# Splitting the background preparation of the layer-1 feed-forward weight pieces into a load stage and a combine-and-store stage, with a new schedule in both phases that host it

A Trainium2 kernel in Tile, reviewed for correctness before it was run.

## The reference

~~~python
import numpy as np
import jax
import jax.numpy as jnp
def _softmax(x, axis=-1):
    return jax.nn.softmax(x, axis=axis)
def _gelu(x):
    return jax.nn.gelu(x, approximate=True)
def _silu(x):
    return jax.nn.silu(x)
def _sigmoid(x):
    return jax.nn.sigmoid(x)
def _layernorm(x, axis=-1, eps=1e-05):
    m = jnp.mean(x, axis=axis, keepdims=True)
    v = jnp.var(x, axis=axis, keepdims=True)
    return (x - m) / jnp.sqrt(v + eps)
def _scatter_add(tgt, idx, src, axis=0):
    return tgt.at[idx].add(src)
def _segment_sum(src, seg, n):
    return jax.ops.segment_sum(src, seg, n)
kernel_name = 'mk_sandwich_d2_jaxref_r4_a6207f'
def setup_inputs(seed: int=0):
    np.random.seed(seed)
    _w = jnp.asarray
    def _L0_attn_setup():
        import jax, jax.numpy as jnp
        import numpy as np
        import math
        EMBED_DIM = 512
        NUM_HEADS = 32
        GROUPS = 4
        HEAD_DIM = EMBED_DIM // NUM_HEADS
        HPG = NUM_HEADS // GROUPS
        key = jax.random.key(seed)
        k_x, k_wq, k_bq, k_wkv, k_bkv = jax.random.split(key, 5)
        B, L = (4, 1024)
        scale = 1.0 / math.sqrt(EMBED_DIM)
        return {'x': jax.random.normal(k_x, (B, L, EMBED_DIM), dtype=jnp.float32), 'Wq': jax.random.normal(k_wq, (EMBED_DIM, EMBED_DIM), dtype=jnp.float32) * scale, 'bq': jax.random.normal(k_bq, (EMBED_DIM,), dtype=jnp.float32) * 0.01, 'Wkv': jax.random.normal(k_wkv, (EMBED_DIM, 2 * HEAD_DIM * GROUPS), dtype=jnp.float32) * scale, 'bkv': jax.random.normal(k_bkv, (2 * HEAD_DIM * GROUPS,), dtype=jnp.float32) * 0.01}
    _L0_attn_in = _L0_attn_setup()
    def _L0_ffn_setup():
        import jax, jax.numpy as jnp
        import numpy as np
        EPS = 1e-08
        def _quantize(w):
            gamma = jnp.mean(jnp.abs(w))
            return jnp.clip(jnp.round(w / (gamma + EPS)), -1.0, 1.0)
        def _bitlinear(x, w):
            return jnp.matmul(x, _quantize(w).T)
        key = jax.random.key(seed)
        k1, k2, k3, k4 = jax.random.split(key, 4)
        d, h = (512, 1408)
        x = jax.random.normal(k1, (4, 512, d), dtype=jnp.float32)
        w1 = jax.random.normal(k2, (h, d), dtype=jnp.float32)
        w2 = jax.random.normal(k3, (h, d), dtype=jnp.float32)
        w3 = jax.random.normal(k4, (d, h), dtype=jnp.float32)
        return {'x': x, 'w1': w1, 'w2': w2, 'w3': w3}
    _L0_ffn_in = _L0_ffn_setup()
    def _L1_attn_setup():
        import jax, jax.numpy as jnp
        import numpy as np
        import math
        D_MODEL = 512
        N_HEADS = 16
        N_KV_HEADS = 4
        MAX_SEQ_LEN = 512
        ROPE_THETA = 10000.0
        DK = D_MODEL // N_HEADS
        B, T = (2, 512)
        def rope_tables(T, dk, theta, dtype=jnp.float32):
            pairs = jnp.arange(dk // 2, dtype=dtype)
            freqs = 1.0 / theta ** (2.0 * pairs / dk)
            pos = jnp.arange(T, dtype=dtype)
            angles = pos[:, None] * freqs[None, :]
            return (jnp.cos(angles), jnp.sin(angles))
        def apply_rope(t, cos, sin):
            te = t[..., 0::2]
            to = t[..., 1::2]
            oe = te * cos - to * sin
            oo = te * sin + to * cos
            return jnp.stack([oe, oo], axis=-1).reshape(t.shape)
        key = jax.random.key(seed)
        k1, k2, k3, k4 = jax.random.split(key, 4)
        s = 1.0 / math.sqrt(D_MODEL)
        x = jax.random.normal(k1, (B, T, D_MODEL), dtype=jnp.float32)
        q_w = jax.random.normal(k2, (D_MODEL, D_MODEL), dtype=jnp.float32) * s
        kv_w = jax.random.normal(k3, (2 * N_KV_HEADS * DK, D_MODEL), dtype=jnp.float32) * s
        c_w = jax.random.normal(k4, (D_MODEL, D_MODEL), dtype=jnp.float32) * s
        return {'x': x, 'q_w': q_w, 'kv_w': kv_w, 'c_w': c_w}
    _L1_attn_in = _L1_attn_setup()
    def _L1_ffn_setup():
        import jax, jax.numpy as jnp
        import numpy as np
        def _sparsify_2to4(h):
            B, S, I = h.shape
            g = h.reshape(B, S, I // 4, 4)
            a = jnp.abs(g)
            _, idx = jax.lax.top_k(a, 2)
            pos = jnp.arange(4)
            mask = (pos == idx[..., 0:1]) | (pos == idx[..., 1:2])
            return (g * mask.astype(g.dtype)).reshape(B, S, I)
        key = jax.random.key(seed)
        k1, k2, k3, k4 = jax.random.split(key, 4)
        B, S, H, I = (4, 512, 512, 2048)
        x = jax.random.normal(k1, (B, S, H), dtype=jnp.float32)
        w_gate = jax.random.normal(k2, (H, I), dtype=jnp.float32) / np.sqrt(H)
        w_up = jax.random.normal(k3, (H, I), dtype=jnp.float32) / np.sqrt(H)
        w_down = jax.random.normal(k4, (I, H), dtype=jnp.float32) / np.sqrt(I)
        return {'x': x, 'w_gate': w_gate, 'w_up': w_up, 'w_down': w_down}
    _L1_ffn_in = _L1_ffn_setup()
    _d = {'L0_attn_x': _L0_attn_in['x'], 'L0_attn_Wq': _L0_attn_in['Wq'], 'L0_attn_bq': _L0_attn_in['bq'], 'L0_attn_Wkv': _L0_attn_in['Wkv'], 'L0_attn_bkv': _L0_attn_in['bkv'], 'L0_ffn_w1': _L0_ffn_in['w1'], 'L0_ffn_w2': _L0_ffn_in['w2'], 'L0_ffn_w3': _L0_ffn_in['w3'], 'L1_attn_q_w': _L1_attn_in['q_w'], 'L1_attn_kv_w': _L1_attn_in['kv_w'], 'L1_attn_c_w': _L1_attn_in['c_w'], 'L1_ffn_w_gate': _L1_ffn_in['w_gate'], 'L1_ffn_w_up': _L1_ffn_in['w_up'], 'L1_ffn_w_down': _L1_ffn_in['w_down']}
    _x0 = _d['L0_attn_x']
    _d['L0_attn_x'] = jax.random.normal(jax.random.fold_in(jax.random.key(seed), 1), (2, 1024, 512), dtype=_x0.dtype)
    del _x0
    return _d
def reference(L0_attn_x, L0_attn_Wq, L0_attn_bq, L0_attn_Wkv, L0_attn_bkv, L0_ffn_w1, L0_ffn_w2, L0_ffn_w3, L1_attn_q_w, L1_attn_kv_w, L1_attn_c_w, L1_ffn_w_gate, L1_ffn_w_up, L1_ffn_w_down):
    def _L0_attn_ref(x, Wq, bq, Wkv, bkv):
        import jax, jax.numpy as jnp
        import numpy as np
        import math
        EMBED_DIM = 512
        NUM_HEADS = 32
        GROUPS = 4
        HEAD_DIM = EMBED_DIM // NUM_HEADS
        HPG = NUM_HEADS // GROUPS
        B, L, _ = x.shape
        q = (x @ Wq + bq).reshape(B, L, GROUPS, HPG, HEAD_DIM)
        kv = (x @ Wkv + bkv).reshape(B, L, GROUPS, 2, HEAD_DIM)
        k, v = (kv[:, :, :, 0], kv[:, :, :, 1])
        scores = jnp.einsum('blghd,blgd->blgh', q, k)[..., None] / math.sqrt(HEAD_DIM)
        attn = jax.nn.softmax(scores, axis=-1)
        out = attn * v[:, :, :, None, :]
        return out.reshape(B, L, EMBED_DIM)
    def _L0_ffn_ref(x, w1, w2, w3):
        import jax, jax.numpy as jnp
        import numpy as np
        EPS = 1e-08
        def _quantize(w):
            gamma = jnp.mean(jnp.abs(w))
            return jnp.clip(jnp.round(w / (gamma + EPS)), -1.0, 1.0)
        def _bitlinear(x, w):
            return jnp.matmul(x, _quantize(w).T)
        x1 = _bitlinear(x, w1)
        x2 = _bitlinear(x, w2)
        hidden = jax.nn.sigmoid(x1) * x2
        return _bitlinear(hidden, w3)
    def _L1_attn_ref(x, q_w, kv_w, c_w):
        import jax, jax.numpy as jnp
        import numpy as np
        import math
        D_MODEL = 512
        N_HEADS = 16
        N_KV_HEADS = 4
        MAX_SEQ_LEN = 512
        ROPE_THETA = 10000.0
        DK = D_MODEL // N_HEADS
        B, T = (2, 512)
        def rope_tables(T, dk, theta, dtype=jnp.float32):
            pairs = jnp.arange(dk // 2, dtype=dtype)
            freqs = 1.0 / theta ** (2.0 * pairs / dk)
            pos = jnp.arange(T, dtype=dtype)
            angles = pos[:, None] * freqs[None, :]
            return (jnp.cos(angles), jnp.sin(angles))
        def apply_rope(t, cos, sin):
            te = t[..., 0::2]
            to = t[..., 1::2]
            oe = te * cos - to * sin
            oo = te * sin + to * cos
            return jnp.stack([oe, oo], axis=-1).reshape(t.shape)
        Bx, Tx, _ = x.shape
        H, HKV, dk = (N_HEADS, N_KV_HEADS, DK)
        rep = H // HKV
        q = x @ q_w.T
        kv = x @ kv_w.T
        k, v = jnp.split(kv, 2, axis=-1)
        q = q.reshape(Bx, Tx, H, dk).transpose(0, 2, 1, 3)
        k = k.reshape(Bx, Tx, HKV, dk).transpose(0, 2, 1, 3)
        v = v.reshape(Bx, Tx, HKV, dk).transpose(0, 2, 1, 3)
        cos, sin = rope_tables(Tx, dk, ROPE_THETA, x.dtype)
        q = apply_rope(q, cos, sin)
        k = apply_rope(k, cos, sin)
        k_ctx = jnp.repeat(k, rep, axis=1)
        v_ctx = jnp.repeat(v, rep, axis=1)
        logits = jnp.einsum('bhqd,bhkd->bhqk', q, k_ctx) / math.sqrt(dk)
        row = jnp.arange(Tx)
        mask = jnp.where(row[None, :] > row[:, None], -jnp.inf, 0.0).astype(x.dtype)
        logits = logits + mask[None, None]
        probs = jax.nn.softmax(logits, axis=-1)
        out = jnp.einsum('bhqk,bhkd->bhqd', probs, v_ctx)
        out = out.transpose(0, 2, 1, 3).reshape(Bx, Tx, D_MODEL)
        return out @ c_w.T
    def _L1_ffn_ref(x, w_gate, w_up, w_down):
        import jax, jax.numpy as jnp
        import numpy as np
        def _sparsify_2to4(h):
            B, S, I = h.shape
            g = h.reshape(B, S, I // 4, 4)
            a = jnp.abs(g)
            _, idx = jax.lax.top_k(a, 2)
            pos = jnp.arange(4)
            mask = (pos == idx[..., 0:1]) | (pos == idx[..., 1:2])
            return (g * mask.astype(g.dtype)).reshape(B, S, I)
        h = jax.nn.silu(jnp.einsum('bsh,hi->bsi', x, w_gate)) * jnp.einsum('bsh,hi->bsi', x, w_up)
        h_sparse = _sparsify_2to4(h)
        return jnp.einsum('bsi,ih->bsh', h_sparse, w_down)
    x = L0_attn_x
    x = x + _layernorm(_L0_attn_ref(_layernorm(x, axis=-1), L0_attn_Wq, L0_attn_bq, L0_attn_Wkv, L0_attn_bkv), axis=-1)
    x = x + _layernorm(_L0_ffn_ref(_layernorm(x, axis=-1), L0_ffn_w1, L0_ffn_w2, L0_ffn_w3), axis=-1)
    x = x + _layernorm(_L1_attn_ref(_layernorm(x, axis=-1), L1_attn_q_w, L1_attn_kv_w, L1_attn_c_w), axis=-1)
    x = x + _layernorm(_L1_ffn_ref(_layernorm(x, axis=-1), L1_ffn_w_gate, L1_ffn_w_up, L1_ffn_w_down), axis=-1)
    return x
_drawn_inputs = setup_inputs
def setup_inputs(seed=0):
    import zlib
    import numpy as np
    out = dict(_drawn_inputs(seed))
    spreads = {}
    factors = {}
    for name, (base, spread) in spreads.items():
        noise = np.random.default_rng([zlib.crc32(name.encode()), seed]).standard_normal(out[name].shape)
        drawn = base * np.exp(spread * noise) if base else spread * noise
        out[name] = jnp.asarray(drawn.astype(out[name].dtype))
    for name, factor in factors.items():
        out[name] = (out[name] * factor).astype(out[name].dtype)
    return out
~~~

## The kernel before

This version passed the check below.

Parts that the change does not touch are left out, as marked.

~~~python
import math
from contextlib import ExitStack
import concourse.bass as bass
import concourse.tile as tile
from concourse import mybir
from concourse.masks import make_causal_mask, make_identity
from concourse._compat import with_exitstack
F32 = mybir.dt.float32
BF16 = mybir.dt.bfloat16
F32R = mybir.dt.float32r
I32 = mybir.dt.int32
AF = mybir.ActivationFunctionType
ALU = mybir.AluOpType
AX = mybir.AxisListType
PSUM = bass.MemoryType.PSUM
P = 128
GT = 4
EPS_LN = 1e-5
@with_exitstack
def two_layer_sandwich(
    ctx: ExitStack,
    tc: tile.TileContext,
# ... lines 23 to 41 left out
):
    nc = tc.nc
    B, T, D = x.shape
    NT = B * T // P
    NG = NT // GT
    TB = T // P
    DC = D // P
    GW = GT * P
    H0 = f0_w1.shape[1]
    HC = H0 // P
    NS = f1_wd.shape[0]
    FF = NS * 4 * P
    xf = x.flatten_outer_dims().rearrange("(t p) d -> p t d", p=P)
    of = out.flatten_outer_dims().rearrange("(t p) d -> p t d", p=P)
    keep = ctx.enter_context(tc.tile_pool(name="keep", bufs=1))
    ps = ctx.enter_context(tc.tile_pool(name="ps", bufs=4, space=PSUM))
    n_o, n_ring = [0], [0]
    def ps_a(name):
        return ps.tile([P, 512], F32, tag="a", name=name)
    def ps_v(name):
        return ps.tile([P, 512], F32, tag="v", name=name, bufs=1)
    def ps_o(name):
# ... lines 64 to 66 left out
        return ps.tile([P, 512], F32, tag="o", name=name, bufs=3)
    def ring(name, dtype=F32, shape=(P, 512)):
        n_ring[0] += 1
        if (n_ring[0] - 1) % 7 % 2:
            return ps.tile(list(shape), dtype, tag="o", name=name, bufs=3)
        return ps.tile(list(shape), dtype, tag="a", name=name)
    def ring8(name):
# ... lines 74 to 77 left out
        if k % 2:
            return ps.tile([P, 512], F32, tag="o", name=name, bufs=3)
        return ps_a(name)
    bank = [ps_a]
    ident = keep.tile([P, P], F32, tag="ident", name="ident")
    make_identity(nc, ident)
    ones = keep.tile([P, P], F32, tag="ones", name="ones")
    nc.gpsimd.memset(ones, 1.0)
    eps_t = keep.tile([P, 1], F32, tag="eps", name="eps_t")
    nc.gpsimd.memset(eps_t, EPS_LN)
    warm = keep.tile([P, 1], F32, tag="warm", name="warm")
    nc.scalar.activation(warm, eps_t, AF.Sqrt)
    x_sb = keep.tile([P, NT, D], F32, tag="x", name="x_sb")
    aw_stack, l0_stack, p0_stack = ExitStack(), ExitStack(), ExitStack()
    p0 = p0_stack.enter_context(tc.tile_pool(name="p0", bufs=1, side="right"))
    w0 = l0_stack.enter_context(tc.tile_pool(name="w0", bufs=1))
    s0 = l0_stack.enter_context(tc.tile_pool(name="s0", bufs=2))
    wq0 = p0.tile([P, DC, D], F32, tag="wq0", name="wq0")
    nc.scalar.dma_start(out=wq0, in_=a0_wq.rearrange("(c p) f -> p c f", p=P))
    wkv0 = p0.tile([P, DC, P], F32, tag="wkv0", name="wkv0")
    nc.scalar.dma_start(out=wkv0, in_=a0_wkv.rearrange("(c p) f -> p c f", p=P))
    w1 = w0.tile([P, DC, H0], F32R, tag="w1", name="w1")
    w2 = w0.tile([P, DC, H0], F32R, tag="w2", name="w2")
    w3 = w0.tile([P, HC, D], F32R, tag="w3", name="w3")
    def big(name, dtype):
        return s0.tile([P, DC * H0], dtype, tag="raw", name=name)
    def load_x(t0, t1):
        for t in range(t0, t1):
            nc.sync.dma_start(out=x_sb[:, t, :], in_=xf[:, t, :])
    def load_w(src, name):
# ... lines 108 to 117 left out
    bias = p0.tile([64, D + P], F32R, tag="bias", name="bias")
    ones_r = p0.tile([64, P], F32R, tag="ones_r", name="ones_r")
    braw = s0.tile([P, 2 * GW], F32, tag="hl", name="braw", bufs=4)[:64, : D + P]
    bhi = s0.tile([P, 2 * GW], F32R, tag="hl", name="bhi", bufs=4)[:64, : D + P]
    nc.gpsimd.memset(braw, 0.0)
    for row in (0, 32):
        nc.sync.dma_start(out=braw[row : row + 1, :D], in_=a0_bq.unsqueeze(0))
        nc.sync.dma_start(out=braw[row : row + 1, D:], in_=a0_bkv.unsqueeze(0))
    nc.gpsimd.tensor_copy(ones_r, ones[:64, :])
    nc.gpsimd.tensor_copy(bhi, braw)
    nc.gpsimd.tensor_tensor(bias, braw, bhi.bitcast(F32), ALU.subtract)
    nc.gpsimd.tensor_copy(bias[0:1, :], braw[0:1, :])
    raw1 = load_w(f0_w1, "w1")
    load_x(GT, 2 * GT)
    raw2 = load_w(f0_w2, "w2")
    load_x(2 * GT, NT)
    def ln_stats(pool, srcs, name, roots=True):
        n = len(srcs)
        st = pool.tile([P, n, 6], F32, tag=f"st{n}", name=f"st_{name}")
        mv = pool.tile([P, n, 2], F32, tag=f"mv{n}", name=f"mv_{name}", bufs=4)
        rs = pool.tile([P, n], F32, tag=f"rs{n}", name=f"rs_{name}", bufs=4)
# ... lines 139 to 141 left out
        if roots:
            nc.scalar.activation(rs, mv[:, :, 1], AF.Sqrt, bias=eps_t)
            nc.vector.reciprocal(rs, rs)
            return mv, rs
        return mv, inverse_root(pool, mv, n, name, rs)
    def inverse_root(pool, mv, n, name, rs=None):
        if rs is None:
            rs = pool.tile([P, n], F32, tag=f"rs{n}", name=f"rs_{name}", bufs=4)
        v = pool.tile([P, 2, n], F32, tag=f"nv{n}", name=f"nv_{name}", bufs=1)
        y = pool.tile([P, n], I32, tag=f"ny{n}", name=f"ny_{name}", bufs=1)
# ... lines 152 to 160 left out
    def ln_apply(dst, src, mv, rs, k):
        nc.vector.tensor_scalar(
            dst, src, mv[:, k, 0:1], rs[:, k : k + 1], ALU.subtract, ALU.mult
        )
    def minus_mean(pool, mv, rs, n):
        nb = pool.tile([P, n], F32, tag=f"nb{n}", name=f"nb{n}", bufs=4)
# ... lines 167 to 171 left out
    def ln_residual(pool, src, t, name):
        mv, rs = ln_stats(pool, [src], name)
        tmp = pool.tile([P, D], F32, tag="tmp", name=f"tmp_{name}")
        ln_apply(tmp, src, mv, rs, 0)
        nc.gpsimd.tensor_tensor(x_sb[:, t, :], x_sb[:, t, :], tmp, ALU.add)
    NGRP, HPG, HD = 4, 8, 16
    NA = NGRP * HPG
# ... lines 179 to 186 left out
    def l0_pre(t):
        xn = s0.tile([P, D], F32, tag="xn", name=f"xna_{t}")
        ln_apply(xn, x_sb[:, t, :], *ln0.pop(t))
        pt = ps_o(f"pt_a0_{t}")
        transpose4(xn, pt)
        xTs[t] = p0.tile([P, DC, P], F32, tag="xT", name=f"xT_{t}", bufs=2)
        nc.scalar.copy(xTs[t].rearrange("p c t -> p (c t)"), pt)
    def l0_post(t):
        xT = xTs.pop(t)
        pq, pkv = ps_a(f"pq0_{t}"), ps_a(f"pkv0_{t}")
        for pa, c0, n, w in ((pq, 0, D, wq0), (pkv, D, P, wkv0)):
            for c in range(DC):
                nc.tensor.matmul(pa[:, :n], xT[:, c, :], w[:, c, :], start=(c == 0), stop=False)
            nc.tensor.matmul(pa[:, :n], ones_r, bias[:, c0 : c0 + n], start=False, stop=True)
        kv = p0.tile([P, NGRP, 2, HD], F32, tag="kv", name=f"kv_{t}", bufs=NT - GT)
        nc.scalar.copy(kv.rearrange("p g s d -> p (g s d)"), pkv[:, :P])
        qk = p0.tile([P, NGRP, HPG, HD], F32, tag="qk", name=f"qk_{t}", bufs=2)
# ... lines 204 to 208 left out
        if k == 0:
            scs[g] = p0.tile([P, GT * NA, 1], F32, tag="sc", name=f"sc_{g}", bufs=NG)
# ... lines 211 to 215 left out
    def l0_softmax(g):
        sc = scs.pop(g)
        mx = p0.tile([P, GT * NA], F32, tag="mx", name=f"mx_{g}", bufs=1)
        nc.vector.tensor_reduce(mx, sc, AX.X, ALU.max)
        at = p0.tile([P, GT * NA, 1], F32, tag="at", name=f"at_{g}", bufs=1)
        nc.vector.tensor_tensor(at, sc, mx.unsqueeze(2), ALU.subtract)
        nc.scalar.activation(at, at, AF.Exp, scale=1.0 / math.sqrt(HD))
        sm = p0.tile([P, GT * NA], F32, tag="mx", name=f"sm_{g}", bufs=1)
# ... lines 224 to 227 left out
    def l0_values(g, at):
        x = Half()
        x.ao = []
        for k in range(GT):
            ao = p0.tile([P, D], F32, tag="ao", name=f"ao_{g}_{k}", bufs=GT)
            nc.vector.tensor_tensor(
                ao.rearrange("p (g h d) -> p g h d", g=NGRP, h=HPG),
                at[:, k * NA : (k + 1) * NA, :]
                .rearrange("p (g h) o -> p g h o", g=NGRP).to_broadcast(full),
                kvs.pop(GT * g + k)[:, :, 1, :].unsqueeze(2).to_broadcast(full),
                ALU.mult,
            )
            x.ao.append(ao)
        x.mv, x.rs = ln_stats(s0, x.ao, f"ao_{g}")
        return x
    def l0_add(g, x):
        for k in range(GT):
            ln_apply(x.ao[k], x.ao[k], x.mv, x.rs, k)
            xt = x_sb[:, GT * g + k, :]
            nc.gpsimd.tensor_tensor(xt, xt, x.ao[k], ALU.add)
    class Half:
        pass
    NQC = H0
    def junk_tile(name):
        return s0.tile([P, 2, GW], F32, tag="hl", name=name, bufs=4).rearrange("p s t -> p (s t)").bitcast(BF16)
    def quant_sums(raw, name):
        part = s0.tile([P, DC], F32, tag="part", name=f"part_{name}")
# ... lines 255 to 260 left out
    def quant_limits(part, name, pt):
        nc.tensor.matmul(pt[:, :DC], ones, part, start=True, stop=True)
        tot = s0.tile([P, 1], F32, tag="tot", name=f"tot_{name}")
        nc.vector.tensor_reduce(tot, pt[:, :DC], AX.X, ALU.add)
        th = s0.tile([P, 2], F32, tag="th", name=f"th_{name}", bufs=3)
# ... lines 266 to 269 left out
    def quant_apply(wt, raw, th, c):
# ... lines 271 to 273 left out
        nc.vector.scalar_tensor_tensor(
            wt.rearrange("p c f -> p (c f)")[:, c * NQC : (c + 1) * NQC],
            w, th[:, 0:1], neg, ALU.is_gt, ALU.subtract,
        )
    def l0_xT_stats(g):
# ... lines 279 to 284 left out
    def l0_xT_norm(x, k):
        x.n[k] = s0.tile([P, D], F32, tag="xn", name=f"xnf_{x.g}_{k}")
        ln_apply(x.n[k], x_sb[:, GT * x.g + k, :], x.mv, x.rs, k)
    def l0_xT(x, ks, pts):
        for k, pt in zip(ks, pts):
            transpose4(x.n.pop(k), pt)
        for k, pt in zip(ks, pts):
            src = pt.rearrange("p (c t) -> p c t", c=DC)
            cols = slice(k * P, (k + 1) * P)
            nc.scalar.copy(x.T[:, 0, :, cols], src)
            nc.vector.tensor_tensor(
                x.T[:, 1, :, cols], src, x.T[:, 0, :, cols].bitcast(F32), ALU.subtract
            )
    def l0_hidden(g, hc, xT):
# ... lines 299 to 307 left out
        h = s0.tile([P, GW], F32, tag="h", name=f"h0_{g}_{hc}")
        nc.scalar.activation(h, p1, AF.Sigmoid)
        nc.vector.tensor_tensor(h, h, p2, ALU.mult)
        hl = s0.tile([P, 2, GW], F32R, tag="hl", name=f"hl0_{g}_{hc}", bufs=4)
        nc.scalar.copy(hl[:, 0, :], h)
        nc.gpsimd.tensor_tensor(hl[:, 1, :], h, hl[:, 0, :].bitcast(F32), ALU.subtract)
        return hl
    pos0 = {}
    def l0_out(g, hc, hl):
# ... lines 317 to 324 left out
        if hc == HC - 1:
            po = pos0.pop(g)
            last = g == NG - 1
            pool = aw if last else s0
            mv, rs = ln_stats(pool, po, f"f0o_{g}")
            if last:
                nb = minus_mean(aw, mv, rs, GT)
            for k in range(GT):
                tmp = pool.tile([P, D], F32, tag="xn", name=f"tmp_{g}_{k}", bufs=2)
# ... lines 334 to 338 left out
                    ln_apply(tmp, po[k], mv, rs, k)
                xt = x_sb[:, GT * g + k, :]
                nc.gpsimd.tensor_tensor(xt, xt, tmp, ALU.add)
    NU = FF // (2 * P)
    HW = GW // 2
    dw = ctx.enter_context(tc.tile_pool(name="dw", bufs=2 * NU, space=bass.MemoryType.DRAM))
    kept, kept_down, pieces = {}, {}, []
    def left_piece(pool, tag, bufs, n, i):
        w = pool.tile([P, 8, 2, P], F32, tag=tag, name=f"wl_{n}_{i}", bufs=bufs)
        nc.sync.dma_start(
            out=w[:, 0:4].rearrange("p b c m -> p (b c m)"), in_=(f1_wg, f1_wu)[i][n]
        )
        a11, a12, a22, a21, s1_, s2_, s4_ = (w[:, k] for k in range(7))
        nc.gpsimd.tensor_tensor(s1_, a21, a22, ALU.add)
        nc.gpsimd.tensor_tensor(s2_, s1_, a11, ALU.subtract)
        nc.gpsimd.tensor_tensor(a21, a11, a21, ALU.subtract)
        nc.gpsimd.tensor_tensor(s4_, a12, s2_, ALU.subtract)
        kept[n, i] = dw.tile([P, 4, 2, P], F32, tag="kept", name=f"kept_{n}_{i}")
        nc.gpsimd.dma_start(out=kept[n, i], in_=w[:, 3:7])
    def right_piece(pool, tag, bufs, S, j):
        w = pool.tile([P, 8, HW], F32, tag=tag, name=f"wr_{S}_{j}", bufs=bufs)
        nc.sync.dma_start(
            out=w[:, 0:4], in_=f1_wd[S].rearrange("p (b j d) -> p b j d", b=4, j=2)[:, :, j, :]
        )
        b11, b21, b22, b12, t1, t2, t4 = (w[:, k] for k in range(7))
        nc.gpsimd.tensor_tensor(t1, b12, b11, ALU.subtract)
        nc.gpsimd.tensor_tensor(t2, b22, t1, ALU.subtract)
        nc.gpsimd.tensor_tensor(b12, b22, b12, ALU.subtract)
        nc.gpsimd.tensor_tensor(t4, b21, t2, ALU.subtract)
        if j == 0:
            kept_down[S] = dw.tile([P, 4, 2, HW], F32, tag="keptd", name=f"keptd_{S}", bufs=NS)
        nc.gpsimd.dma_start(out=kept_down[S][:, :, j, :], in_=w[:, 3:7])
    pieces += [(left_piece, n, i) for n in range(NU) for i in range(2)]
    pieces += [(right_piece, S, j) for S in range(NS) for j in range(2)]
    def next_piece(pool, tag, bufs):
        if pieces:
            f, a, b = pieces.pop(0)
            f(pool, tag, bufs, a, b)
    NH, NKV, DK = 16, 4, 32
    REP = NH // NKV
    QK = D + NKV * DK
    NQ = T // GW
    dq = ctx.enter_context(
        tc.tile_pool(name="dq", bufs=B * NQ, space=bass.MemoryType.DRAM)
    )
    def transposed(src, pt, n=4):
        for c in range(n):
            nc.tensor.transpose(pt[:, c * P : (c + 1) * P], src[:, c * P : (c + 1) * P], ident)
    class Batch:
        pass
# ... lines 389 to 407 left out
    def project_parts(st, i, on_act=False):
# ... lines 409 to 412 left out
        def first():
            if ig == 0:
                st.d[G] = dq.tile([2, P, NKV + 1, GW], F32, tag="dq", name=f"dq_{nm}")
                pool = aw if st.b == 0 else s1
                st.v[G] = pool.tile([P, GT, NKV * DK], F32, tag="v", name=f"v_{nm}", bufs=NQ)
                if G not in st.ln:
                    a1_stats(st, G)
            mv, rs, nb = st.ln[G]
            xn = aw.tile([P, D], F32, tag="xn", name=f"xn1_{nm}", bufs=2)
# ... lines 422 to 430 left out
            h.xT = aw.tile([P, DC, P], F32, tag="xT", name=f"xT1_{nm}", bufs=2)
            nc.scalar.copy(h.xT.rearrange("p c t -> p (c t)"), pt)
        def second():
# ... lines 434 to 445 left out
            h.ra = aw.tile([P, NH + NKV, DK], F32, tag="ra", name=f"ra_{nm}", bufs=2)
            rbs = [
                aw.tile([P, NKV, DK], F32, tag="rbk", name=f"rbk_{nm}"),
                aw.tile([P, D], F32, tag="xn", name=f"rbq_{nm}", bufs=2)
# ... lines 450 to 453 left out
            ):
# ... lines 455 to 460 left out
                for par in range(2):
# ... lines 462 to 464 left out
                    )
                nc.gpsimd.tensor_tensor(ra_h, ra_h, rb_h, ALU.add)
        def third():
            pq, pk = bank[0](f"pqT_{nm}"), bank[0](f"pkT_{nm}")
# ... lines 469 to 471 left out
            hi, lo = [
                aw.tile([P, NKV + 1, P], F32R, tag=f"hl{n}", name=f"hl{n}_{nm}") for n in range(2)
            ]
            for pt, c0, c1 in ((pk, NKV, NKV + 1), (pq, 0, NKV)):
                src = pt[:, : (c1 - c0) * P].rearrange("p (c t) -> p c t", t=P)
                nc.scalar.copy(hi[:, c0:c1, :], src)
                nc.vector.tensor_tensor(
                    lo[:, c0:c1, :], src, hi[:, c0:c1, :].bitcast(F32), ALU.subtract
                )
            for n, half in enumerate((hi, lo)):
                nc.sync.dma_start(out=st.d[G][n, :, :, cols], in_=half.bitcast(F32))
        return [first, second, third]
    with tc.manual_schedule(engines={mybir.EngineType.PE}):
# ... lines 485 to 547 left out
        def outs(n):
            for _ in range(n):
                l0_out(*pend.pop(0))
        for g in range(NG):
            nxt = None
            for hc in range(HC):
                pend.append((g, hc, l0_hidden(g, hc, xs.T)))
                if g == 0 and hc == 0:
                    for c in range(DC):
                        quant_apply(w3, raw3, th3, c)
                if g == NG - 1 and hc == HC - 1:
                    parts[GT][1]()
                    parts[GT + 1][0]()
                    parts[GT + 1][1]()
                if hc == HC - 1:
                    outs(2)
                elif hc != 2 and (g > 0 or hc > 2):
                    outs(1)
                if g + 1 < NG:
                    if hc == 2:
                        at = l0_softmax(g + 1)
# ... lines 569 to 583 left out
                        parts = [project_parts(batch(0), i, on_act=i > GT + 1) for i in range(TB)]
                    if 1 <= hc <= 2 * GT:
                        if hc % 2:
                            parts[hc // 2][0]()
                            if hc > 1:
                                parts[hc // 2 - 1][2]()
                        else:
                            parts[hc // 2 - 1][1]()
                    elif hc == 2 * GT + 1:
                        parts[GT - 1][2]()
                        done[0] = GT
                        parts[GT][0]()
                if (g, hc) < (NG - 2, 4):
                    if hc % 2 == 1 or (g, hc) == (NG - 2, 0):
                        next_piece(p0, "wq0", 1)
                if g == NG - 2 and hc == 4:
                    p0_stack.close()
                    aw = aw_stack.enter_context(tc.tile_pool(name="aw", bufs=1, side="right"))
                    wq1 = aw.tile([P, DC, D], F32, tag="wq1", name="wq1")
                    wkv1 = aw.tile([P, DC, 256], F32, tag="wkv1", name="wkv1")
                    nc.sync.dma_start(out=wq1, in_=a1_wq.rearrange("(c p) f -> p c f", p=P))
                    nc.sync.dma_start(out=wkv1, in_=a1_wkv.rearrange("(c p) f -> p c f", p=P))
                    cos_t = aw.tile([P, TB, 32], F32, tag="cos", name="cos_t")
                    sin_t = aw.tile([P, TB, 32], F32, tag="sin", name="sin_t")
                    nc.sync.dma_start(out=cos_t, in_=rope_cos.rearrange("(t p) f -> p t f", p=P))
                    nc.sync.dma_start(out=sin_t, in_=rope_sin.rearrange("(t p) f -> p t f", p=P))
                    cosq_t = aw.tile([P, TB, 32], F32, tag="cosq", name="cosq_t")
                    sinq_t = aw.tile([P, TB, 32], F32, tag="sinq", name="sinq_t")
# ... lines 612 to 617 left out
    wc_pool = at_stack.enter_context(tc.tile_pool(name="wc", bufs=1))
    s1 = at_stack.enter_context(tc.tile_pool(name="s1", bufs=2))
    wc1 = wc_pool.tile([P, DC, D], F32, tag="wc1", name="wc1")
    nc.sync.dma_start(out=wc1, in_=a1_wc.rearrange("(c p) f -> p c f", p=P))
    identb = wc_pool.tile([P, P], BF16, tag="identb", name="identb")
    nc.vector.tensor_copy(identb, ident)
    cmaskb = wc_pool.tile([P, P], BF16, tag="cmaskb", name="cmaskb")
    cmask = s1.tile([P, D], F32, tag="xn", name="cmask", bufs=1)[:, :P]
    make_causal_mask(nc, cmask, mask_val=-3.0e38)
    nc.vector.tensor_copy(cmaskb, cmask)
    onesb = wc_pool.tile([P, P], BF16, tag="onesb", name="onesb")
    nc.gpsimd.memset(onesb, 1.0)
    pms = []
    for k in range(2):
        pm = wc_pool.tile([P, GT, REP, DK], BF16, tag=f"pm{k}", name=f"pm{k}")
        nc.gpsimd.memset(pm, 0.0)
        pms.append(pm)
    n_pm = 0
    def in_pieces(m, name):
# ... lines 637 to 639 left out
        r1 = s1.tile([P, GT, REP], F32, tag="r1", name=f"r1_{name}")
        nc.vector.tensor_copy(pm[:, :, :, 0], m)
        nc.vector.tensor_tensor(r1, m, pm[:, :, :, 0], ALU.subtract)
        nc.vector.tensor_copy(pm[:, :, :, 1], r1)
        nc.vector.tensor_tensor(pm[:, :, :, 2], r1, pm[:, :, :, 1], ALU.subtract)
        return pm
    def pieces_T(pm, name):
# ... lines 647 to 649 left out
        mT = s1.tile([P, GW], BF16, tag="mT", name=f"mT_{name}")
        nc.scalar.copy(mT, pt.rearrange("p i t -> p (i t)"))
        return mT
    def load_q(tk):
        tk.q = s1.tile([P, REP, GW], F32, tag="q4", name=f"q4_{tk.nm}", bufs=4)
# ... lines 655 to 657 left out
    def load_k(st, G):
        st.k[G] = s1.tile([P, NKV, GW], F32, tag="k4", name=f"k4_{st.b}_{G}", bufs=3)
# ... lines 660 to 662 left out
    def score_step(tk, ii, ch, heads):
# ... lines 664 to 667 left out
        for r in heads:
# ... lines 669 to 681 left out
            junk = s1.tile(
# ... lines 683 to 688 left out
    def minus_log(v, m, name):
        def tmp(tag, dtype=F32):
            return s1.tile([P, GT, REP], dtype, tag=tag, name=f"{tag}_{name}", bufs=1)
# ... lines 692 to 701 left out
        nc.vector.reciprocal(z, z)
        nc.vector.scalar_tensor_tensor(z, fr, R2, z, ALU.subtract, ALU.mult)
        nc.vector.tensor_tensor(z2, z, z, ALU.mult)
        nc.vector.tensor_scalar(p, z2, 1.0 / 9.0, 1.0 / 7.0, ALU.mult, ALU.add)
# ... lines 706 to 712 left out
    def shifts(tk):
        m, sm = tk.mx[:, :, :, 0], tk.sm[:, :, :, 0]
        if tk.Q > 0:
            n = tk.Q + 1
            m = s1.tile([P, GT, REP], F32, tag="mfin", name=f"mfin_{tk.nm}")
            nc.vector.tensor_reduce(m, tk.mx[:, :, :, :n], AX.X, ALU.min)
            d = s1.tile([P, GT, REP, n], F32, tag="md", name=f"md_{tk.nm}")
            nc.vector.tensor_tensor(
                d, m.unsqueeze(3).to_broadcast([P, GT, REP, n]), tk.mx[:, :, :, :n], ALU.subtract
            )
            nc.scalar.activation(d, d, AF.Exp)
            nc.vector.tensor_tensor(d, d, tk.sm[:, :, :, :n], ALU.mult)
            sm = s1.tile([P, GT, REP], F32, tag="sfin", name=f"sfin_{tk.nm}")
# ... lines 726 to 729 left out
    def prob_step(tk, j):
# ... lines 731 to 745 left out
        for pr in range(2):
            p = s1.tile([P, 2, GW], F32, tag="pT", name=f"pT_{tk.nm}_{j}_{pr}", bufs=4)
            for e in range(2):
                nc.scalar.activation(p[:, e, c0:], pas[2 * pr + e][:, c0:], AF.Exp)
            if jj >= 0:
                nc.gpsimd.affine_select(
                    out=p[:, :, c0 : c0 + P], in_=p[:, :, c0 : c0 + P],
                    compare_op=ALU.is_ge, fill=0.0, base=0,
# ... lines 754 to 756 left out
    def value_step(tk, j):
# ... lines 758 to 768 left out
        if j == last:
            if g == 0:
                st.oT[tk.Q] = s1.tile([P, NKV, GW], F32, tag="oT", name=f"oT_{tk.nm}", bufs=1)
            nc.vector.tensor_copy(st.oT[tk.Q][:, g, :], tk.po)
    def output_parts(st, Q):
        def part(ii):
# ... lines 775 to 783 left out
            tmp = s1.tile([P, D], F32, tag="xn", name=f"tmpy_{nm}", bufs=1)
            ln_apply(tmp, py, mv, rs, 0)
            nc.gpsimd.tensor_tensor(xt, xt, tmp, ALU.add)
        return [lambda ii=ii: part(ii) for ii in range(GT)]
    tw = aw_stack.enter_context(tc.tile_pool(name="tw", bufs=1, side="right"))
    tasks = []
    for b in range(B):
        for Q in range(NQ):
            for g in range(NKV):
                tk = Task()
                tk.b, tk.Q, tk.g, tk.n, tk.nm = b, Q, g, len(tasks), f"{b}_{Q}_{g}"
                tk.pT = {}
                tasks.append(tk)
    due = {}
    def later(step, parts, apart=1):
        for k, f in enumerate(parts):
            due.setdefault(step + k * apart, []).append(f)
    w1a = None
    derived = {}
    def load_unit(n):
        derived[n] = []
        for i, src in enumerate((f1_wg, f1_wu)):
            pool = w1b if n % 3 == 2 else w1a
            w = pool.tile(
                [P, 7, 2, P], F32, tag="w7", name=f"w7_{n}_{i}", bufs=2 if n % 3 == 2 else 4
# ... lines 809 to 811 left out
            )
            nc.sync.dma_start(out=w[:, 3:7], in_=kept[n % NU, i])
            derived[n].append([w[:, k] for k in range(7)])
    def sides(xT, xd):
        b11, b12 = xT[:, 0:2, :HW], xT[:, 0:2, HW:]
        b21, b22 = xT[:, 2:4, :HW], xT[:, 2:4, HW:]
        nc.vector.tensor_tensor(xd[:, 0], b12, b11, ALU.subtract)
        nc.vector.tensor_tensor(xd[:, 1], b22, xd[:, 0], ALU.subtract)
        nc.vector.tensor_tensor(b12, b22, b12, ALU.subtract)
        nc.vector.tensor_tensor(xd[:, 2], b21, xd[:, 1], ALU.subtract)
        return (b11, b21, b22, xd[:, 0], xd[:, 1], b12, xd[:, 2])
    loaded = [0]
    def finish(b, i):
# ... lines 825 to 835 left out
    with tc.manual_schedule(engines={mybir.EngineType.PE}):
# ... lines 837 to 847 left out
        def scores_up_to(n, step, between=lambda: None):
            nonlocal pos
            while pos < min(n, len(s_steps)):
                tk, ii, ch = s_steps[pos]
                if ii == 0 and ch == 0:
                    load_upto(tk.n + 2)
                    assert loaded[0] > tk.n
                    tk.mx = s1.tile([P, GT, REP, NQ], F32, tag="mxs", name=f"mxs_{tk.nm}", bufs=3)
                    tk.sm = s1.tile([P, GT, REP, NQ], F32, tag="sms", name=f"sms_{tk.nm}", bufs=3)
# ... lines 857 to 860 left out
                if pos == s_end[tk.n]:
                    shifts(tk)
                    later(first[tk.n] - 1, [lambda tk=tk: maxima_T(tk)])
        RATE = 4.0 / 3.0
        def wanted(step):
# ... lines 866 to 888 left out
        scores_up_to(wanted(-1), -1)
        for f in due.pop(-1):
            f()
        n1 = first[NQ * NKV]
        begins = [(1, i, 4 + i * (n1 - 20) // TB) for i in range(TB)]
        for b, i, at in begins:
            hold = []
            def begin(b=b, i=i, hold=hold):
                hold.extend(project_parts(batch(b), i))
                hold[0]()
            def end(b=b, i=i, hold=hold):
                hold[2]()
                finish(b, i)
            later(at, [begin, lambda hold=hold: hold[1](), end])
        for k in range(len(pieces)):
            later(5 + 5 * k, [lambda: next_piece(tw, "w8", 2)])
        assert 5 * len(pieces) < len(t_steps) - 3 * GT * NQ
        f1_first = Task()
        def f1_begin():
            nonlocal w1a
            aw_stack.close()
            w1a = ctx.enter_context(tc.tile_pool(name="w1a", bufs=1, side="right"))
            load_unit(0)
            load_unit(1)
            f1_first.xT = w1a.tile([P, DC, GW], F32, tag="xT", name="xTg1_0")
            f1_first.xd = w1a.tile([P, 3, 2, HW], F32, tag="xd", name="xdg1_0")
            f1_first.mv, f1_first.rs = ln_stats(s1, [x_sb[:, k, :] for k in range(GT)], "f1_0", roots=False)
        def f1_tile(k):
            xn = s1.tile([P, D], F32, tag="xn", name=f"xnf1_{k}", bufs=1)
# ... lines 918 to 924 left out
            if k == GT - 1:
                f1_first.B = sides(f1_first.xT, f1_first.xd)
        later(len(t_steps) - 3 * GT * NQ, [f1_begin])
        for k in range(GT):
            later(len(t_steps) - GT * NQ + k, [lambda k=k: f1_tile(k)])
        prev = []
        def values(step):
            if len(prev) < 2 and step < len(t_steps):
                return
            ptk, pj = prev.pop(0)
            value_step(ptk, pj)
            if pj == GT * ptk.Q + GT - 1 and ptk.g == NKV - 1:
                later(step + 1, output_parts(ptk.st, ptk.Q))
        for step, (tk, j) in enumerate(t_steps):
            prob_step(tk, j)
            prev.append((tk, j))
            waiting = [lambda: values(step)]
            def between():
                while waiting:
                    waiting.pop()()
            scores_up_to(wanted(step), step, between)
            between()
            for f in due.pop(step, []):
                f()
        values(len(t_steps))
        while due:
            step = min(due)
            for f in due.pop(step):
                f()
    at_stack.close()
    w1b = ctx.enter_context(tc.tile_pool(name="w1b", bufs=1))
    s2 = ctx.enter_context(tc.tile_pool(name="s2", bufs=2))
    down = {}
    def load_down(g, S):
        w = w1b.tile([P, 7, 2, HW], F32, tag="wd7", name=f"wd7_{g}_{S}", bufs=2)
        nc.sync.dma_start(
            out=w[:, 0:3].rearrange("p b j d -> p (b j d)"), in_=f1_wd[S][:, : 3 * D]
        )
        nc.sync.dma_start(out=w[:, 3:7], in_=kept_down[S])
        down[g, S] = [w[:, k] for k in range(7)]
    chain, slots = [], [0]
# ... lines 966 to 969 left out
    def choose(all=False):
        share = sum(w for w, _ in chain) / max(1, slots[0])
        slots[0] -= 1
        while chain and (all or share > 0.2):
            w, f = chain.pop(0)
            f()
            share -= w
# ... lines 977 to 984 left out
    def f1_unit(u, nm, B, w, h, ab, then):
        b11, b21, b22, t1, t2, t3, t4 = B
        gate = w1a.tile([P, 2, GW], F32, tag="gate", name=f"gate_{nm}", bufs=2)
        p5 = w1a.tile([P, 2, HW], F32, tag="p5", name=f"p5_{nm}", bufs=1)
# ... lines 989 to 997 left out
        for i in range(2):
            product(pb[i], w[i][0], b11, first=True)
            nc.scalar.copy(dst[i][:, 0, :HW], pb[i])
            product(pc[i], w[i][4], t1, first=True)
            nc.scalar.copy(p5[:, i, :], pc[i])
            if i == 0 and prior:
# ... lines 1004 to 1007 left out
        for i in range(2):
            product(pb[i], w[i][5], t2)
            nc.scalar.copy(dst[i][:, 0, HW:], pb[i])
            product(pa[i], w[i][1], b21, first=True)
            add(dst[i][:, 0, :HW], pa[i])
        if prior:
            prior.size()
        choose()
        for i in range(2):
            product(pb[i], w[i][3], t3)
            nc.scalar.copy(dst[i][:, 1, HW:], pb[i])
            product(pc[i], w[i][6], b22)
            add(dst[i][:, 0, HW:], pc[i])
            add(dst[i][:, 1, HW:], p5[:, i, :])
        choose()
        for i in range(2):
            product(pb[i], w[i][2], t4)
            nc.scalar.copy(dst[i][:, 1, :HW], pb[i])
        me = last[0] = Task()
        me.sigmoid = lambda: nc.scalar.activation(au, gate, AF.Sigmoid)
        def multiply():
            nc.vector.tensor_tensor(gate, gate, au, ALU.mult)
# ... lines 1030 to 1035 left out
    def f1_hidden(g, S, B, then):
        pool = w1a if S == 0 else s2
        h = pool.tile([P, 4, GW], F32, tag=f"h{S}", name=f"h1_{g}_{S}", bufs=1)
        ab = s2.tile([P, 4, GW], F32, tag="ab", name=f"ab_{g}_{S}", bufs=1)
        for u in range(2):
            n = NU * g + 2 * S + u
            if n + 2 < NU * NG:
                load_unit(n + 2)
            if S < 2 and u == 1:
                load_down(g, S)
            f1_unit(u, f"{g}_{S}_{u}", B, derived.pop(n), h, ab, then)
        return h
    def choice(nm, h, ab):
        ops = []
        def op2(us, *a):
            ops.append((us, lambda: nc.vector.tensor_tensor(*a)))
        g1 = s2.tile([P, 3, GW], BF16, tag="g1", name=f"g1_{nm}", bufs=1)
        g2 = s2.tile([P, 2, GW], BF16, tag="g2", name=f"g2_{nm}", bufs=1)
        g3 = s2.tile([P, GW], BF16, tag="g3", name=f"g3_{nm}", bufs=1)
# ... lines 1055 to 1057 left out
        sa = s2.tile([P, 2, GW], BF16, tag="sa", name=f"sa_{nm}", bufs=1)
        sb = s2.tile([P, 2, GW], BF16, tag="sb", name=f"sb_{nm}", bufs=1)
        op2(0.7, sa, g1[:, 0:2, :], g2, ALU.add)
        op2(0.7, sb, g1[:, 1:3, :], g2, ALU.add)
        op2(0.4, sa[:, 0, :], sa[:, 0, :], g3, ALU.add)
        op2(0.4, sa[:, 1, :], sa[:, 1, :], g1[:, 0, :], ALU.subtract)
        op2(0.4, sb[:, 0, :], g1[:, 2, :], sb[:, 0, :], ALU.subtract)
        op2(0.4, sb[:, 1, :], sb[:, 1, :], g3, ALU.add)
        for j, (s, lim, op) in enumerate((
            (sa[:, 0, :], 2.0, ALU.is_ge), (sa[:, 1, :], 1.0, ALU.is_ge),
            (sb[:, 0, :], 0.0, ALU.is_ge), (sb[:, 1, :], 1.0, ALU.is_le),
        )):
            ops.append((0.7, lambda j=j, s=s, lim=lim, op=op: nc.vector.scalar_tensor_tensor(
                h[:, j, :], s, lim, h[:, j, :], op, ALU.mult
            )))
        return ops
    sums = {}
    def token_sums(g, S, h):
        x = s2.tile([P, 3, 2, HW], F32, tag="hx", name=f"hx_{g}_{S}")
        a11, a12 = h[:, 0:2, :HW], h[:, 2:4, :HW]
        a21, a22 = h[:, 0:2, HW:], h[:, 2:4, HW:]
        sums[S] = (a11, a12, a22, a21, x[:, 0], x[:, 1], x[:, 2])
        return [
            (0.7, lambda a=a: nc.vector.tensor_tensor(*a)) for a in (
                (x[:, 0], a21, a22, ALU.add), (x[:, 1], x[:, 0], a11, ALU.subtract),
                (a21, a11, a21, ALU.subtract), (x[:, 2], a12, x[:, 1], ALU.subtract),
            )
        ]
# ... lines 1086 to 1088 left out
    def f1_down(g, S, k, acc):
        a11, a12, a22, s3_, s1_, s2_, s4_ = sums[S]
        b11, b21, b22, t3, t1, t2, t4 = down[g, S]
        pairs = ((a11, b11), (s1_, t1), (a12, b21), (s2_, t2), (s4_, b22), (s3_, t3), (a22, t4))
        for m, (a, b) in enumerate(pairs):
            for j in range(2):
# ... lines 1095 to 1100 left out
    def f1_collect(nm, acc):
        o = s2.tile([P, 2, GW], F32, tag="xo", name=f"o_{nm}")
        p15 = s2.tile([P, 2, HW], F32, tag="p15", name=f"p15_{nm}", bufs=1)
        e = s2.tile([P, 2, HW], F32, tag="e", name=f"e_{nm}", bufs=1)
# ... lines 1105 to 1120 left out
    def norm_items(srcs, nm, use):
        n = len(srcs)
        st = s2.tile([P, n, 6], F32, tag=f"st{n}", name=f"st_{nm}")
        mv = s2.tile([P, n, 2], F32, tag=f"mv{n}", name=f"mv_{nm}", bufs=4)
        def one(k):
            nc.vector.bn_stats(out=st[:, k, :], in_=srcs[k])
            nc.vector.bn_aggr(out=mv[:, k, :], in_=st[:, k, :])
        return [(0.9, lambda k=k: one(k)) for k in range(n)] + [
            (2.8, lambda: use(mv, inverse_root(s2, mv, n, nm)))
        ]
    def f1_store(g, k, collected, late, final):
        o, finish_o = collected
        def add_x(i, mv, rs):
            t = GT * g + k + 2 * i
            ln_apply(o[:, i, :], o[:, i, :], mv, rs, i)
            nc.gpsimd.tensor_tensor(x_sb[:, t, :], x_sb[:, t, :], o[:, i, :], ALU.add)
            nc.gpsimd.dma_start(out=of[:, t, :], in_=x_sb[:, t, :])
        def use(mv, rs):
            for i in range(2):
                add_x(i, mv, rs)
        if final:
            for i in range(2):
                t = GT * g + k + 2 * i
                mv, rs = ln_stats(s2, [o[:, i, :]], f"f1_{g}_{k}_{i}")
                if i == 0:
# ... lines 1146 to 1149 left out
                    finish_o()
                    eng, queue = nc.gpsimd, nc.gpsimd
                else:
                    ln_apply(o[:, 1, :], o[:, 1, :], mv, rs, 0)
# ... lines 1154 to 1159 left out
        if late:
            fill(items, 4)
        elif g == NG - 1:
            use(*ln_stats(s2, [o[:, i, :] for i in range(2)], f"f1_{g}_{k}"))
        else:
            run(items)
    def f1_norm(g):
        tiles = [x_sb[:, GT * g + k, :] for k in range(GT)]
        pairs = [
            s2.tile([P, 2, D], F32, tag="xo", name=f"xnf1_{g}_{k}") for k in range(GT // 2)
# ... lines 1170 to 1179 left out
        return xns, norm_items(tiles, f"f1n_{g}", use), [
            (0.0, lambda k=k: scale(k)) for k in range(GT)
        ]
    def f1_xT(g, xns):
        xT = w1a.tile([P, DC, GW], F32, tag="xT", name=f"xTg1_{g}")
        xd = w1a.tile([P, 3, 2, HW], F32, tag="xd", name=f"xdg1_{g}")
# ... lines 1186 to 1192 left out
    B = f1_first.B
    E = mybir.EngineType
    with tc.manual_schedule(engines={E.PE, E.Activation, E.DVE, E.SP, E.Pool}):
        for g in range(NG):
            more = g + 1 < NG
            hs = []
            for S in range(NS):
                def then(ops, S=S):
                    if S == 0:
                        return ops + token_sums(g, 0, hs[0])
                    if S == 1 and more:
                        return ops + norm
# ... lines 1205 to 1220 left out
            if more:
                B = sides(xT, xd)
# ... lines 1223 to 1238 left out
):
# ... lines 1240 to 1285 left out
    for name, a in ins.items():
        arrays[f"in_{name}"] = a
        args.append(
            nc.dram_tensor(f"in_{name}", a.shape, mybir.dt.from_np(a.dtype), kind="ExternalInput").ap()
        )
    shape = tuple(np.shape(L0_attn_x))
    args.append(nc.dram_tensor("out", shape, F32, kind="ExternalOutput").ap())
# ... lines 1293 to 1297 left out
~~~

## The change

The 24 weight pieces of the last feed-forward block are prepared while earlier layers run: each is loaded, four GpSimd sums are formed, and the results go to DRAM tiles for later. The change separates the load (`begin_piece`) from the sums and the store (`end_piece`), with a FIFO `begun` between them. The load is issued ahead of the sums, so GpSimd should find its data already in SBUF. In layer 0 a piece begins on even `hc` and ends one trip later; in the attention phase it begins three steps before it ends.

~~~diff
--- before.py
+++ after.py
@@ -347,34 +347,38 @@
         w = pool.tile([P, 8, 2, P], F32, tag=tag, name=f"wl_{n}_{i}", bufs=bufs)
         nc.sync.dma_start(
             out=w[:, 0:4].rearrange("p b c m -> p (b c m)"), in_=(f1_wg, f1_wu)[i][n]
         )
+        kept[n, i] = dw.tile([P, 4, 2, P], F32, tag="kept", name=f"kept_{n}_{i}")
         a11, a12, a22, a21, s1_, s2_, s4_ = (w[:, k] for k in range(7))
-        nc.gpsimd.tensor_tensor(s1_, a21, a22, ALU.add)
-        nc.gpsimd.tensor_tensor(s2_, s1_, a11, ALU.subtract)
-        nc.gpsimd.tensor_tensor(a21, a11, a21, ALU.subtract)
-        nc.gpsimd.tensor_tensor(s4_, a12, s2_, ALU.subtract)
-        kept[n, i] = dw.tile([P, 4, 2, P], F32, tag="kept", name=f"kept_{n}_{i}")
-        nc.gpsimd.dma_start(out=kept[n, i], in_=w[:, 3:7])
+        return kept[n, i], w, (
+            (s1_, a21, a22, ALU.add), (s2_, s1_, a11, ALU.subtract),
+            (a21, a11, a21, ALU.subtract), (s4_, a12, s2_, ALU.subtract),
+        )
     def right_piece(pool, tag, bufs, S, j):
         w = pool.tile([P, 8, HW], F32, tag=tag, name=f"wr_{S}_{j}", bufs=bufs)
         nc.sync.dma_start(
             out=w[:, 0:4], in_=f1_wd[S].rearrange("p (b j d) -> p b j d", b=4, j=2)[:, :, j, :]
         )
-        b11, b21, b22, b12, t1, t2, t4 = (w[:, k] for k in range(7))
-        nc.gpsimd.tensor_tensor(t1, b12, b11, ALU.subtract)
-        nc.gpsimd.tensor_tensor(t2, b22, t1, ALU.subtract)
-        nc.gpsimd.tensor_tensor(b12, b22, b12, ALU.subtract)
-        nc.gpsimd.tensor_tensor(t4, b21, t2, ALU.subtract)
         if j == 0:
             kept_down[S] = dw.tile([P, 4, 2, HW], F32, tag="keptd", name=f"keptd_{S}", bufs=NS)
-        nc.gpsimd.dma_start(out=kept_down[S][:, :, j, :], in_=w[:, 3:7])
+        b11, b21, b22, b12, t1, t2, t4 = (w[:, k] for k in range(7))
+        return kept_down[S][:, :, j, :], w, (
+            (t1, b12, b11, ALU.subtract), (t2, b22, t1, ALU.subtract),
+            (b12, b22, b12, ALU.subtract), (t4, b21, t2, ALU.subtract),
+        )
     pieces += [(left_piece, n, i) for n in range(NU) for i in range(2)]
     pieces += [(right_piece, S, j) for S in range(NS) for j in range(2)]
-    def next_piece(pool, tag, bufs):
-        if pieces:
-            f, a, b = pieces.pop(0)
-            f(pool, tag, bufs, a, b)
+    begun = []
+    def begin_piece(pool, tag, bufs):
+        f, a, b = pieces.pop(0)
+        begun.append(f(pool, tag, bufs, a, b))
+    def end_piece():
+        if begun:
+            to, w, ops = begun.pop(0)
+            for op in ops:
+                nc.gpsimd.tensor_tensor(*op)
+            nc.gpsimd.dma_start(out=to, in_=w[:, 3:7])
     NH, NKV, DK = 16, 4, 32
     REP = NH // NKV
     QK = D + NKV * DK
     NQ = T // GW
@@ -592,11 +596,12 @@
                     elif hc == 2 * GT + 1:
                         parts[GT - 1][2]()
                         done[0] = GT
                         parts[GT][0]()
-                if (g, hc) < (NG - 2, 4):
-                    if hc % 2 == 1 or (g, hc) == (NG - 2, 0):
-                        next_piece(p0, "wq0", 1)
+                if (g, hc) < (NG - 2, 3):
+                    end_piece()
+                    if hc % 2 == 0:
+                        begin_piece(p0, "wq0", 1)
                 if g == NG - 2 and hc == 4:
                     p0_stack.close()
                     aw = aw_stack.enter_context(tc.tile_pool(name="aw", bufs=1, side="right"))
                     wq1 = aw.tile([P, DC, D], F32, tag="wq1", name="wq1")
@@ -900,9 +905,10 @@
                 hold[2]()
                 finish(b, i)
             later(at, [begin, lambda hold=hold: hold[1](), end])
         for k in range(len(pieces)):
-            later(5 + 5 * k, [lambda: next_piece(tw, "w8", 2)])
+            later(2 + 5 * k, [lambda: begin_piece(tw, "w8", 2)])
+            later(5 + 5 * k, [end_piece])
         assert 5 * len(pieces) < len(t_steps) - 3 * GT * NQ
         f1_first = Task()
         def f1_begin():
             nonlocal w1a
~~~

## The check

The check is the build for the chip, then a run in the instruction-level simulator with its race detector on. The run must end, and the outputs must be finite and agree with the reference within bounds. The ways it can end:

A. it passes
B. a data race: two accesses to the same memory (SBUF, PSUM or DRAM) that nothing orders, a PSUM bank conflict among them
C. a semaphore race: a wait that different increments can meet, or an increment or clear that is not ordered with a wait and can change what the wait sees
D. deadlock or hang: instructions wait on each other for ever, whether the build finds the cycle, the simulator stops, or the run times out
E. NaN or inf turns up in an output or on the way
F. wrong values: finite, but they differ from the reference by more than the check allows
G. a read of memory that was never written or still holds another tile's data, or an access out of bounds
H. the build refuses the kernel: no space, an operand or instruction that the hardware rules do not allow, or a check of the builder such as low-precision accumulation
I. the chip stops the program with an error

## The review, before the run

Sizes: NT = 16, NG = 4, HC = 1408/128 = 11, NU = 8, NS = 4. `pieces` holds 16 left and 8 right entries, 24 in all.

**Begins against ends in layer 0 (least trusted).** The guard is `if (g, hc) < (NG - 2, 3):`, that is (2, 3). Inside it, `end_piece()` runs on every trip and `begin_piece(p0, "wq0", 1)` on even `hc`.
- g = 0 begins at hc 0, 2, 4, 6, 8, 10: 6 pieces. The one from (0,10) ends at (1,0).
- g = 1 likewise: 6 pieces. The one from (1,10) ends at (2,0).
- g = 2 begins at hc 0 and 2. The piece from (2,0) ends at (2,1).
- The piece from (2,2) needs an end at (2,3), but (2,3) < (2,3) is false.

So 14 pieces begin and 13 end. Piece 13, `left_piece(6, 1)`, stays in `begun`. At (2,4) `p0_stack.close()` runs while that piece's `w` is a `p0` tile with its sums and store still to come. `aw` then opens on the same right side, with `wq1`, `wkv1` and the rope tables.

**Attention phase.** `len(pieces)` is 10. Begins fall at steps 2, 7, …, 47 and ends at 5, 10, …, 50. `begun` is a FIFO that enters with one leftover, so each end serves the previous piece.
- Step 5 pops piece 13. Its four GpSimd operations and `w[:, 3:7]` use a tile whose pool was closed long before.
- If the builder keeps no claim on that memory, the operations read and write bytes now given to `aw` tiles.
- If the builder holds the pool until the last accessor, these operations can run early, because they need only the piece's own load. No slot cycle follows.

**The other end of the queue.** Ten ends serve pieces 13 to 22. Piece 23, `right_piece(3, 1)`, begins at step 47 and is never ended; no later line calls `end_piece`. `kept_down[3][:, :, 1, :]` is therefore never stored.

`load_down` copies a whole kept tile with `nc.sync.dma_start(out=w[:, 3:7], in_=kept_down[S])`. For S = 3, half of that source was never written and is NaN-filled in the simulator. Those values are the `t3, t1, t2, t4` operands of the down products. Even if the closed-pool access is tolerated, the kernel cannot finish correctly.

**Checked and found safe.**
- Arithmetic: operand order in the tuples matches the old calls. `a21` and `b12` are overwritten only after their other readers.
- Stored range: `w[:, 3:7]` still covers the modified fourth block and the three new ones.
- Slot size: a left piece is 8·2·128·4 = 8 KiB per partition, a right piece 8·256·4 = 8 KiB, and `wq0` 8 KiB.
- Starting at (0,0) instead of (0,1): the load still waits for `wq0` to be released by its PE readers.
- `w8` with `bufs=2`: even with the lag, at most two `tw` pieces are open. The begin at step 12 follows the end of piece 14 at step 10.
- Assert: 50 < 96 − 24 = 72 holds, and every piece step precedes `f1_begin`, which closes `tw`.
- `begin_piece` lost its `if pieces` guard, but 14 + 10 = 24 pops match exactly.
- DRAM tiles: 16 `kept` and 4 `keptd`, the same numbers as their `bufs`.
- PSUM, semaphores and PE order are untouched. GpSimd handles SBUF only here.

**How it shows.** The root is one missing end. It gives an access to a tile after its pool has gone, and a read of a kept half that nothing wrote. Both are bad-memory reads. The builder might instead reject the late access, the race detector might see it against the `aw` loads, or NaN might be what is reported. A plain wrong value is unlikely, because the unwritten half is NaN.

A 1%, B 8%, C 1%, D 6%, E 17%, F 2%, G 43%, H 21%, I 1%.

Forecast: G.

## The result

The version produced NaN or inf.

~~~text
NonfiniteError: keptd_3_6311 has 131072 nan elements, 50%
~~~

## The repair

A later version passed the same check. Against the failing version:

~~~diff
--- before.py
+++ after.py
@@ -593,19 +593,19 @@
                                 parts[hc // 2 - 1][2]()
                         else:
                             parts[hc // 2 - 1][1]()
                     elif hc == 2 * GT + 1:
                         parts[GT - 1][2]()
                         done[0] = GT
                         parts[GT][0]()
                 if (g, hc) < (NG - 2, 3):
                     end_piece()
-                    if hc % 2 == 0:
+                    if hc % 2 == 0 and (g, hc) < (NG - 2, 2):
                         begin_piece(p0, "wq0", 1)
                 if g == NG - 2 and hc == 4:
                     p0_stack.close()
                     aw = aw_stack.enter_context(tc.tile_pool(name="aw", bufs=1, side="right"))
                     wq1 = aw.tile([P, DC, D], F32, tag="wq1", name="wq1")
                     wkv1 = aw.tile([P, DC, 256], F32, tag="wkv1", name="wkv1")
                     nc.sync.dma_start(out=wq1, in_=a1_wq.rearrange("(c p) f -> p c f", p=P))
                     nc.sync.dma_start(out=wkv1, in_=a1_wkv.rearrange("(c p) f -> p c f", p=P))
                     cos_t = aw.tile([P, TB, 32], F32, tag="cos", name="cos_t")
~~~

## Why

**The fault.** A piece is now prepared by two calls that must pair up, and layer 0 makes one more begin than end. These lines govern it:

`if (g, hc) < (NG - 2, 3):`
`end_piece()`
`if hc % 2 == 0:`
`begin_piece(p0, "wq0", 1)`

With NG = 4 the bound is (2, 3), and HC = 11.
- Groups 0 and 1 each begin at hc 0, 2, 4, 6, 8 and 10, which makes 12 pieces.
- Group 2 begins at hc 0 and hc 2, which brings the count to 14, indices 0 to 13.
- A begin at an even hc is ended on the next trip. The piece of (0, 10) ends at (1, 0), that of (1, 10) at (2, 0), and that of (2, 0) at (2, 1).
- The piece of (2, 2) would end at (2, 3), which the guard excludes.

So 13 pieces end and index 13, `left_piece(6, 1)`, stays in `begun`.

**From the leftover to the message.** The loop `for k in range(len(pieces)):` then sees 10 pieces, with begins at steps 2 to 47 and ends at steps 5 to 50. `end_piece` pops the oldest entry, so step 5 serves index 13 and every later end serves the piece before its own. Step 50 serves index 22, `right_piece(3, 0)`. Index 23, `right_piece(3, 1)`, is begun at step 47 and never popped.

Its store to `kept_down[S][:, :, j, :]` with S = 3 and j = 1 is therefore never issued. The tile has shape `[P, 4, 2, HW]`, which is 128·4·2·256 = 262144 elements. The missing j = 1 half is 131072 elements. The message gives the same count: `keptd_3_6311 has 131072 nan elements, 50%`. The simulator fills unwritten memory with NaN, and `load_down` copies the whole tile with `in_=kept_down[S]`.

**The repair.** One line changes: `if hc % 2 == 0 and (g, hc) < (NG - 2, 2):`. The begin at (2, 2) disappears. Layer 0 now makes 13 begins, the last at (2, 0), and 13 ends, the last at (2, 1). At (2, 2) `end_piece` finds `begun` empty and does nothing. Eleven pieces go to the attention phase, with begins at 2 to 52 and ends at 5 to 55. That is still below the bound of 96 − 24 = 72 in the assert.

Each end then serves its own piece, so index 23 is stored. This cures the fault: the missing store exists again, and no value is masked. It also removes the use of a `p0` tile after `p0_stack.close()`. The tuples of operations, the two piece functions, the step numbers in `later` and the outer guard are unchanged by the repair, so they did not have to change; the outer guard is one side of the mismatch, and widening it instead was not tried.

**Not settled.** The message does not show whether the NaN was noticed when the DMA read the tile or at another point. It also does not show what became of index 13, whose sums were emitted after its pool was closed. The tool named only `keptd_3_6311`; whether `kept_6_1` held right values is unknown.

## On a chip

By the code, the store of that half is missing on any machine, so a chip would feed the down products of S = 3 whatever bytes that DRAM held, so nothing would make the results right, and wrong ones need not be NaN. The NaN itself comes from the simulator's fill; nothing shown says what such DRAM holds on a chip, and no chip run is shown.

## The review in hindsight

The review found the cause and chose the wrong letter. It counted "14 pieces begin and 13 end", followed the FIFO to the piece that nobody ends, and named the unwritten half: "`kept_down[3][:, :, 1, :]` is therefore never stored". The tool's 50% of `keptd_3_6311` fits that half.

The slip is in the classing: "Both are bad-memory reads." This assumed that the read would be reported as unwritten memory. The review had already written that the half "is NaN-filled in the simulator" and that its values pass through a plain DMA. Unwritten DRAM appears as NaN values, so the finiteness check was the natural reporter, yet E received 17% against 43% for G.

The closed-pool access was also given as a ground for G and H. The printed code left that outcome open, and the tool did not report it. The never-stored half was certain from the counts and deserved to decide the forecast.

## What to carry to other kernels

When one call is split into a begin and an end joined by a queue, count the begins and ends of each phase separately, including the last trip that the guard admits. Where each end falls on the next admitted trip, a begin on the final one has no trip left to end it.
With a FIFO, a leftover that no extra end pops shifts the later pairings, so the missing work appears at the last entry, far from the faulty guard. A count of total pops can look right while an item is never finished.
In this simulator, memory that was never written holds NaN, so a skipped store can be reported as non-finite values.
